# A change to a kernel

A Trainium2 kernel in Tile for eight cores. Each change is traced through the code before it is run; then its result is given, and at the end why.

## The inputs

From the reference program:

~~~python
kernel_name = 'mk_adj_resnorm_d4_adj_r2_60d617'
~~~

The reference program's inputs, by name, type and shape, before any split over the cores:

~~~text
x: bfloat16 [4096, 256]
adj: bfloat16 [4096, 4096]
L0_gnn_W1: bfloat16 [512, 256]
L0_gnn_b1: bfloat16 [256]
L0_gnn_W2: bfloat16 [512, 256]
L0_gnn_b2: bfloat16 [256]
L1_gnn_W: bfloat16 [8, 256, 32]
L1_gnn_b: bfloat16 [8, 32]
L2_gnn_W1: bfloat16 [128, 256]
L2_gnn_b1: bfloat16 [128]
L2_gnn_W2: bfloat16 [256, 128]
L2_gnn_b2: bfloat16 [256]
L3_gnn_W: bfloat16 [256, 256]
L3_gnn_b: bfloat16 [256]
~~~

## The kernel

This version passes the check below.

~~~python
import heapq
import concourse.bass as bass
from concourse import mybir
from concourse.libnrt import ArmIdentity, get_dma_mask_from_physical
from concourse.masks import make_identity
BF = mybir.dt.bfloat16
F32 = mybir.dt.float32
ACT = mybir.ActivationFunctionType
OP = mybir.AluOpType
R = 8
NT = 4
GROUP = [list(range(8))]
ARMS = 512
XW = 258
def input_shard_spec():
    return {"adj": (("core_a", "core_b", "hbm"), None)}
class Prog:
    def __init__(self):
        self.t = 0.0
        self.q = []
        self.n = 0
    def after(self, delay, fn):
        heapq.heappush(self.q, (self.t + delay, self.n, fn))
        self.n += 1
    def unit(self, dur, fn):
        while self.q and self.q[0][0] <= self.t + 1e-9:
            heapq.heappop(self.q)[2]()
        fn()
        self.t += dur
    def flush(self, upto=1e9):
        upto += self.t
        while self.q and self.q[0][0] <= upto:
            t, _, fn = heapq.heappop(self.q)
            self.t = max(self.t, t)
            fn()
def kernel(tc, ins, outs):
    nc = tc.nc
    out = outs[0]
    adj, x = ins["adj"], ins["x"]
    with (
        tc.sbuf_pool(name="res", bufs=1) as res,
        tc.sbuf_pool(name="tmp", bufs=5) as tmp,
        tc.psum_pool(name="agg", bufs=1) as aggp,
        tc.psum_pool(name="wps", bufs=2) as wpsp,
        tc.psum_pool(name="tps", bufs=2) as tpsp,
    ):
        def T(shape, dt, name, **kw):
            return res.tile(shape, dt, name=name, **kw)
        AT = [[T([128, 8, 256], BF, f"AT{h}_{c}") for c in range(4)] for h in range(2)]
        An = [T([128, 2, 1024], BF, f"An{h}") for h in range(2)]
        X = T([128, 32, XW], BF, "X", tag="X")
        xo = T([128, NT, 256], BF, "xo")
        W1 = T([128, 4, 256], BF, "W1")
        b1 = T([128, 256], BF, "b1")
        ident = T([128, 128], BF, "ident")
        ones = T([128, 128], BF, "ones")
        eps5 = T([128, 1], F32, "eps5")
        warm = T([128, 1], F32, "warm")
        FH = [T([128, R, XW], BF, f"FH{i}") for i in range(1, NT)]
        FH0 = [T([128, R, 128 + 2 * f], BF, f"FH0{f}") for f in range(2)]
        F1 = [T([128, R, 256], BF, f"F1{i}") for i in range(NT)]
        FU = [T([128, R, 128], BF, f"FU{i}") for i in range(NT)]
        F3 = [T([128, R, 256], BF, f"F3{i}") for i in range(1, NT)]
        F30 = [T([128, R, 128], BF, f"F30{f}") for f in range(2)]
        FO = [T([128, R, 256], BF, f"FO{i}") for i in range(NT)]
        bufs = FH0 + FH + F1 + FU + F30 + F3 + FO
        shared = {id(FH[1]): FH[2], id(F1[2]): F1[3]}
        slot, n_slots = {}, 0
        for b in bufs[:-NT]:
            slot[id(b)] = n_slots
            n_slots += id(b) not in shared
        fo_slot = [n_slots, n_slots, n_slots + 1, n_slots + 2, n_slots + 3]
        def blk(i, r, j):
            m = r * 4 + j
            return AT[i // 2][m // 8][:, m % 8, (i % 2) * 128:(i % 2 + 1) * 128]
        dr = T([128, NT, 2], F32, "dr")
        dg = T([128, NT, 2], F32, "dg")
        de = T([128, NT, 2], F32, "de")
        de2 = T([128, NT, 1], F32, "de2")
        sr = T([128, NT, 2], F32, "sr")
        zr = T([128, 256], BF, "zr")
        xr = T([128, 256], BF, "xr")
        sv = T([128, NT], F32, "sv")
        xT = [T([128, 2, 128], BF, f"xT{i}") for i in range(NT)]
        hT = [T([128, 2, 128], BF, f"hT{i}") for i in range(NT)]
        h = [T([128, XW], BF, f"h{i}") for i in range(NT)]
        xh = [T([128, 256], F32, f"xh{i}") for i in range(NT)]
        x1 = [T([128, 256], BF, f"x1{i}") for i in range(NT)]
        xb1 = [T([128, 256], F32, f"xb1{i}") for i in range(NT)]
        vbs = [T([128, 256], F32, f"vbs{i}") for i in range(NT)]
        ur = [T([128, 128], BF, f"ur{i}") for i in range(NT)]
        b1r = [T([128, 128], F32, f"b1r{i}") for i in range(NT)]
        z = [T([128, 256], F32, f"z{i}") for i in range(NT)]
        g3 = [T([128, 256], BF, f"g3{i}") for i in range(NT)]
        g30 = [T([128, 128], BF, f"g30{f}") for f in range(2)]
        xb3 = [T([128, 256], F32, f"xb3{i}") for i in range(NT)]
        W1T = T([128, 2, 128], BF, "W1T")
        W2T = T([128, 256], BF, "W2T")
        W3T = T([128, 2, 256], BF, "W3T")
        nb2 = T([128, 256], BF, "nb2")
        Wcc = T([128, 2, 256], BF, "Wcc")
        junk = T([128, 256], BF, "junk")
        vb2c = T([128, 256], F32, "vb2c")
        vb3c = T([128, 256], F32, "vb3c")
        bcc = T([128, 256], F32, "bcc")
        mm = nc.tensor.matmul
        V = nc.vector
        nc.vector.memset(b1[:], 0.0)
        nc.vector.memset(eps5[:], 1e-5)
        make_identity(nc, ident[:])
        nc.vector.memset(ones[:], 1.0)
        nc.vector.memset(X[:, :, 256:257], 1.0)
        with tc.manual_schedule():
            def rows(r0, n):
                return x[bass.ds(r0, n * 128), :].rearrange("(t p) f -> p t f", p=128)
            def ldx(eng, q):
                return eng.dma_start(out=X[:, q * 4:(q + 1) * 4, 0:256], in_=rows(q * 512, 4))
            def lda(hh, c, t0, t1):
                return nc.sync.dma_start(out=AT[hh][c][:, t0:t1], in_=adj[hh * 256:(hh + 1) * 256, c * 1024 + t0 * 128:c * 1024 + t1 * 128], transpose=True)
            def ldw(q):
                return nc.scalar.dma_start(out=W1[:, 2 * q:2 * q + 2], in_=ins["L0_gnn_W1"][q * 256:(q + 1) * 256, :].rearrange("(k p) f -> p k f", p=128))
            def behind(load, other):
                tc.add_manual_dep(load.ins, other.ins.name,
                                  mybir.DependencyInfo(mybir.DependencyClass.Sync, mybir.DependencyReason.DATA), reason="queue order")
            nc.scalar.dma_start(out=b1[0:1, :], in_=ins["L0_gnn_b1"].rearrange("(o f) -> o f", o=1))
            tr_ld, nat = [], []
            for hh in range(2):
                ldx(nc.sync, hh)
                nat.append(nc.sync.dma_start(out=An[hh][:], in_=adj[hh * 256:(hh + 1) * 256, 0:1024].rearrange("(a p) m -> p a m", p=128)))
            behind(nc.gpsimd.remote_dma_hostgen_rebase(), nat[0])
            for c in range(1, 4):
                for hh in range(2):
                    cuts = (0, 4, 8) if c == 3 else (0, 8)
                    for t0, t1 in zip(cuts, cuts[1:]):
                        tr_ld.append(lda(hh, c, t0, t1))
            behind(tr_ld[0], nat[0])
            pid = nc.scalar.partition_id()
            nc.scalar.dma_start(out=xo[:], in_=rows(pid * 512, 4))
            ldw(0)
            nc.scalar.activation(warm[:], eps5[:], ACT.Sqrt)
            cctx = tc.collective(replica_groups=GROUP, shared_outs=[b[:] for b in bufs], sems=n_slots + 4)
            cc = cctx.__enter__()
            held = []
            def bcast(buf, src, dst=None):
                sem = cc.sems[slot[id(buf)]]
                dst = buf[:] if dst is None else dst
                src = src if isinstance(src, bass.AP) else src[:]
                inc = cc.remote_dma_broadcast_einops(dst, src, remote_sem=sem, repeat="R p f -> S p R f")
                held.append((inc, dst))
                if id(buf) not in shared:
                    cc.wait_inc(sem, sum(n for n, _ in held), acquire=[d for _, d in held])
                    held.clear()
            P = Prog()
            def transp(dst, src_ap, nblk, copy=nc.scalar.copy):
                ps = tpsp.tile([128, nblk, 128], BF, name="tp", tag="tp")
                P.t += 0.066 * nblk
                for k in range(nblk):
                    nc.tensor.transpose(ps[:, k], src_ap[:, k * 128:(k + 1) * 128], ident[:])
                copy(dst, ps[:])
            def agg_ps(i):
                return aggp.tile([128, 512], F32, name=f"agg{i}")
            def evac(ps_ap, cols=256, parts=1):
                a = tmp.tile([128, cols], BF, name="ev", tag=f"ev{cols}")
                n = cols // parts
                for p in range(parts):
                    nc.scalar.copy(a[:, p * n:(p + 1) * n], ps_ap[:, p * n:(p + 1) * n])
                return a
            def wtile(dur=0.0):
                P.t += dur
                return wpsp.tile([128, 256], F32, name="w", tag="w")
            def moments(t):
                st = tmp.tile([128, 6], F32, name="st", tag="st")
                mv = tmp.tile([128, 2], F32, name="mv", tag="mv")
                V.bn_stats(st[:], t[:])
                V.bn_aggr(mv[:], st[:])
                return mv
            def rstd(var, scale=1.0, bias=None):
                sd = tmp.tile([128, 1], F32, name="sd", tag="sd")
                nc.scalar.activation(sd[:], var, ACT.Sqrt, scale=scale, bias=eps5[:] if bias is None else bias)
                V.reciprocal(sd[:], sd[:])
                return sd
            def std2(sd, q, sc, bi):
                nc.scalar.activation(sd[:, 0:1], q[:], ACT.Sqrt, scale=sc, bias=bi)
                nc.scalar.activation(sd[:, 1:2], q[:], ACT.Sqrt, bias=eps5[:])
            def variance(t):
                q = tmp.tile([128, 1], F32, name="q", tag="q")
                nc.scalar.activation(junk[:], t[:], ACT.Square, scale=1.0 / 16, accum_out=q[:])
                return q
            def norm(dst, t, mv, sd):
                V.tensor_scalar(dst, t[:], mv[:, 0:1], sd[:], op0=OP.subtract, op1=OP.mult)
            wu = tpsp.tile([128, 128], F32, name="wu", tag="tp")
            for _ in range(25):
                mm(wu[:], lhsT=ident[:], rhs=ident[:], start=True, stop=True)
            ps = [agg_ps(i) for i in range(2)]
            wpre = [wpsp.tile([128, 2, 256], F32, name="wpre", tag="w") for _ in range(2)]
            for i in range(NT):
                mm(wpre[i // 2][:, i % 2], lhsT=ones[:], rhs=b1[:], start=(i % 2 == 0), stop=False, skip_group_check=True)
            def l0a(i, c, rng=(0, 8)):
                for t in range(*rng):
                    mm(ps[i][:, 0:257], lhsT=AT[i // 2][c][:, t, (i % 2) * 128:(i % 2 + 1) * 128],
                       rhs=X[:, c * 8 + t, 0:257], start=(c == 0 and t == 0), stop=(c == 3 and t == 7))
            def pre0(i):
                for k in range(2):
                    mm(wpre[i // 2][:, i % 2], lhsT=xT[i][:, k], rhs=W1[:, k], start=False, stop=False, skip_group_check=True)
            def degs(pair):
                q = slice(pair[0], pair[0] + 2)
                for i in pair:
                    V.tensor_scalar_add(dg[:, i, 0:1], ps[i][:, 256:257], 1e-8)
                    V.tensor_scalar_add(dg[:, i, 1:2], ps[i][:, 256:257], 1.0)
                nz = tmp.tile([128, 2, 1], F32, name="nz", tag="nz")
                ez = tmp.tile([128, 2, 1], F32, name="ez", tag="ez")
                V.tensor_scalar(ez[:], dg[:, q, 1:2], 0.0, 1e30, op0=OP.is_equal, op1=OP.mult)
                V.tensor_scalar(nz[:], dg[:, q, 1:2], 0.0, None, op0=OP.not_equal)
                V.tensor_tensor(dg[:, q, 1:2], dg[:, q, 1:2], ez[:], op=OP.add)
                def root():
                    nc.scalar.activation(dr[:, q], dg[:, q], ACT.Sqrt)
                def fin():
                    V.reciprocal(dr[:, q], dr[:, q])
                    V.tensor_tensor(dr[:, q, 1:2], dr[:, q, 1:2], nz[:], op=OP.mult)
                    for i in pair:
                        V.tensor_copy(h[i][:, 256:257], dr[:, i, 1:2])
                return root, fin
            def tr0a(i, a, copy=nc.scalar.copy):
                aT = tmp.tile([128, 2, 128], BF, name="aT", tag="aT")
                transp(aT[:], a, 2, copy)
                return aT
            def m0a(i, aT):
                w = wpre[i // 2][:, i % 2]
                for k in range(2):
                    mm(w, lhsT=aT[:, k], rhs=W1[:, 2 + k], start=False, stop=(k == 1), skip_group_check=True)
            def h0a(i):
                w = wpre[i // 2][:, i % 2]
                if i:
                    V.tensor_scalar_max(h[i][:, 0:256], w, 0.0)
                    bcast(FH[i - 1], h[i])
                else:
                    V.tensor_scalar_max(h[0][:, 0:128], w[:, 0:128], 0.0)
                    bcast(FH0[0], h[0][:, 0:128])
                    V.tensor_scalar_max(h[0][:, 128:256], w[:, 128:256], 0.0)
            def dee(pair):
                q = slice(pair[0], pair[0] + 2)
                V.tensor_scalar(de[:, q], dg[:, q], 1e-5, None, op0=OP.mult)
                V.tensor_tensor(de2[:, q], de[:, q, 1:2], dg[:, q, 0:1], op=OP.mult)
                V.tensor_tensor(sr[:, q], dg[:, q], dr[:, q], op=OP.mult)
            def hx(i):
                transp(hT[i][:], h[i], 2)
                V.tensor_tensor(xh[i][:], xo[:, i], h[i][:, 0:256], op=OP.add)
            u = l0a
            for i in range(NT):
                V.memset(h[i][:, 257:258], 0.0)
            def c4(i, c):
                u(i, c, (0, 4))
                u(i + 1, c, (0, 4))
                u(i, c, (4, 8))
                u(i + 1, c, (4, 8))
            def xt(i):
                transp(xT[i][:], xo[:, i], 2, V.tensor_copy)
            def tp0(hh, g):
                if hh or g < 2:
                    pst = tpsp.tile([128, 2, 2, 128], BF, name="tp", tag="tp")
                else:
                    pst = aggp.tile([128, 2, 2, 256], BF, name=f"agg{g}")
                for t in range(2):
                    for a in range(2):
                        nc.tensor.transpose(pst[:, t, a, 0:128], An[hh][:, a, (2 * g + t) * 128:(2 * g + t + 1) * 128], ident[:])
                copy = V.tensor_copy if (g + hh) % 2 else nc.scalar.copy
                copy(AT[hh][0][:, 2 * g:2 * g + 2].rearrange("p t (a n) -> p t a n", a=2), pst[:, :, :, 0:128])
            def u2(i, g):
                u(i, 0, (2 * g, 2 * g + 2))
                u(i + 1, 0, (2 * g, 2 * g + 2))
            behind(ldx(nc.scalar, 2), nat[0])
            for g in range(4):
                tp0(0, g)
            behind(ldx(nc.gpsimd, 3), nat[1])
            for g in range(3):
                u2(0, g)
            tp0(1, 0)
            tp0(1, 1)
            u2(0, 3)
            ps += [agg_ps(i) for i in range(2, NT)]
            u2(2, 0)
            tp0(1, 2)
            u2(2, 1)
            tp0(1, 3)
            for q, t in ((4, 0), (5, 1), (6, 2), (7, 3)):
                behind(ldx(nc.scalar, q), tr_ld[t])
            behind(ldw(1), tr_ld[3])
            xt(0)
            u(2, 0, (4, 6))
            u(3, 0, (4, 6))
            xt(1)
            u(2, 0, (6, 8))
            u(3, 0, (6, 8))
            xt(2)
            pre0(0)
            xt(3)
            pre0(1)
            c4(0, 1)
            pre0(2)
            pre0(3)
            c4(2, 1)
            c4(0, 2)
            u(2, 2)
            u(3, 2)
            u(0, 3, (0, 4))
            u(1, 3, (0, 4))
            u(0, 3, (4, 8))
            a0 = evac(ps[0][:, 0:256])
            u(1, 3, (4, 8))
            a1 = evac(ps[1][:, 0:256])
            u(2, 3, (0, 1))
            aT0 = tr0a(0, a0, V.tensor_copy)
            u(2, 3, (1, 4))
            aT1 = tr0a(1, a1)
            m0a(0, aT0)
            h0a(0)
            root01, fin01 = degs((0, 1))
            u(2, 3, (4, 8))
            a2 = evac(ps[2][:, 0:256])
            root01()
            u(3, 3, (0, 3))
            m0a(1, aT1)
            fin01()
            bcast(FH0[1], h[0][:, 128:258])
            h0a(1)
            dee((0, 1))
            u(3, 3, (3, 6))
            aT2 = tr0a(2, a2)
            u(3, 3, (6, 8))
            a3 = evac(ps[3][:, 0:256])
            root23, fin23 = degs((2, 3))
            aTt = []
            def rest0():
                aTt.append(tr0a(3, a3))
                root23()
                fin23()
            def rest1():
                m0a(2, aT2)
                m0a(3, aTt[0])
                h0a(2)
                h0a(3)
                dee((2, 3))
            P.after(0.6, rest0)
            P.after(1.2, rest1)
            for i in range(NT):
                P.after(2.6 + 0.4 * i, lambda i=i: hx(i))
            WL = T([128, 32, XW], BF, "WL", tag="X")
            wl = WL[:].rearrange("p a b -> p (a b)")
            W2 = wl[:, 0:1024].rearrange("p (k f) -> p k f", k=4)
            Wc = wl[:, 1024:1536].rearrange("p (k h e) -> p k h e", k=2, h=8)
            Wcf = wl[:, 1024:1536].rearrange("p (k f) -> p k f", k=2)
            V1 = wl[:, 1536:1792]
            V2 = wl[:, 1792:2048]
            V3 = wl[:, 2048:2560].rearrange("p (k f) -> p k f", k=2)
            b2 = wl[:, 2560:2816]
            bc = wl[:, 2816:3072]
            vb1 = wl[:, 3072:3200]
            vb2 = wl[:, 3200:3456]
            vb3 = wl[:, 3456:3712]
            ld = nc.sync.dma_start
            ld(out=W2, in_=ins["L0_gnn_W2"].rearrange("(k p) f -> p k f", p=128))
            ld(out=b2, in_=ins["L0_gnn_b2"][:].partition_broadcast(128))
            ld(out=bc, in_=ins["L1_gnn_b"].rearrange("h e -> (h e)").partition_broadcast(128))
            for k in range(2):
                ld(out=Wc[:, k], in_=ins["L1_gnn_W"][:, k * 128:(k + 1) * 128, :].rearrange("h p e -> p h e"))
            ld(out=V1, in_=ins["L2_gnn_W1"][:, :])
            for k in range(2):
                ld(out=V2[:, k * 128:(k + 1) * 128], in_=ins["L2_gnn_W2"][k * 128:(k + 1) * 128, :])
            for k in range(2):
                ld(out=V3[:, k], in_=ins["L3_gnn_W"][k * 128:(k + 1) * 128, :])
            ld(out=vb1, in_=ins["L2_gnn_b1"][:].partition_broadcast(128))
            ld(out=vb2, in_=ins["L2_gnn_b2"][:].partition_broadcast(128))
            for k in range(2):
                ld(out=vb3[:, k * 128:(k + 1) * 128], in_=ins["L3_gnn_b"][k * 128:(k + 1) * 128].partition_broadcast(128))
            def centre(dst, src):
                st = tmp.tile([128, 6], F32, name="st", tag="st")
                mv = tmp.tile([128, 2], F32, name="mv", tag="mv")
                V.bn_stats(st[:], src)
                V.bn_aggr(mv[:], st[:])
                V.tensor_scalar(dst, src, mv[:, 0:1], None, op0=OP.subtract)
            def wprep():
                V.tensor_scalar(nb2[:], b2, -1.0, None, op0=OP.mult)
                for i in range(NT):
                    V.tensor_tensor(xh[i][:], xh[i][:], b2, op=OP.add)
            W2n = T([128, 256], BF, "W2n")
            W3n = T([128, 2, 256], BF, "W3n")
            def wc():
                for k in range(2):
                    centre(Wcc[:, k], Wcf[:, k])
                centre(bcc[:], bc)
            def w1t():
                transp(W1T[:], V1, 2)
                for i in range(NT):
                    V.tensor_scalar(b1r[i][:], vb1, dr[:, i, 1:2], None, op0=OP.mult)
            def w2t():
                transp(W2n[:].rearrange("p (k o) -> p k o", k=2), V2, 2)
                centre(W2T[:], W2n[:])
                centre(vb2c[:], vb2)
            def w3t(o):
                transp(W3n[:, :, o * 128:(o + 1) * 128], V3[:, o], 2)
                if o:
                    for k in range(2):
                        centre(W3T[:, k], W3n[:, k])
                    centre(vb3c[:], vb3)
            def stage(F, epi, kind, order):
                ps = [agg_ps(i) for i in range(NT)]
                dur = 0.265 if kind == "T1" else 0.53
                left = [2 * NT] * NT
                def unit(i, j, half):
                    first = left[i] == 2 * NT
                    last = left[i] == 1
                    if kind == "nat" and j == 0:
                        c = slice(128 * half, 128 + 129 * half)
                        for r in range(R):
                            mm(ps[i][:, c], lhsT=blk(i, r, j), rhs=FH0[half][:, r, 0:128 + half],
                               start=(first and r == 0), stop=False, skip_group_check=True)
                    elif kind == "T":
                        for r in range(R):
                            mm(ps[i][:, half * 128:(half + 1) * 128], lhsT=F(j, r, half), rhs=blk(i, r, j),
                               start=(first and r == 0), stop=(last and r == R - 1), skip_group_check=True)
                    else:
                        for r in range(4 * half, 4 * half + 4):
                            if kind == "nat":
                                mm(ps[i][:, 0:257], lhsT=blk(i, r, j), rhs=F[j - 1][:, r, 0:257],
                                   start=False, stop=(last and r == R - 1), skip_group_check=True)
                            else:
                                mm(ps[i][:, 0:128], lhsT=F[j][:, r], rhs=blk(i, r, j), start=(first and r == 0), stop=False)
                    left[i] -= 1
                for i, j, half in order:
                    P.unit(dur, lambda: unit(i, j, half))
                    if left[i] == 0:
                        epi(i, ps[i])
            I4 = range(NT)
            def halves(pairs):
                return [(i, j, q) for i, j in pairs for q in range(2)]
            ord22 = halves([(i, j) for j in (0, 1) for i in I4] + [(i, j) for i in I4 for j in (2, 3)])
            late0 = []
            def e0b(i, pst):
                a = evac(pst[:, 0:256])
                V.scalar_tensor_tensor(sv[:, i:i + 1], in0=pst[:, 256:257], scalar=dr[:, i, 1:2], in1=dr[:, i, 1:2], op0=OP.add, op1=OP.mult)
                aT = tmp.tile([128, 2, 128], BF, name="aT", tag="aT")
                w = wtile()
                def pre():
                    for k in range(2):
                        mm(w[:], lhsT=hT[i][:, k], rhs=W2[:, k], start=(k == 0), stop=False)
                def main():
                    for k in range(2):
                        mm(w[:], lhsT=aT[:, k], rhs=W2[:, 2 + k], start=False, stop=(k == 1))
                    t0 = tmp.tile([128, 256], F32, name="t0", tag="t0")
                    t = tmp.tile([128, 256], F32, name="t", tag="t")
                    V.tensor_tensor(t0[:], w[:], nb2[:], op=OP.max)
                    V.tensor_tensor(t[:], t0[:], xh[i][:], op=OP.add)
                    mv = moments(t)
                    def fin():
                        norm(x1[i][:], t, mv, rstd(mv[:, 1:2]))
                        bcast(F1[i], x1[i])
                        if i == NT - 1:
                            for n, fn in enumerate(late0):
                                P.after(0.8 * n, fn)
                    P.after(1.6, fin)
                    def res1():
                        xm = tmp.tile([128, 256], F32, name="xm", tag="xm")
                        centre(xm[:], x1[i][:])
                        V.tensor_tensor(xb1[i][:], xm[:], bcc[:], op=OP.add)
                    late0.append(res1)
                    late0.append(lambda: V.tensor_scalar(vbs[i][:], vb2c[:], sv[:, i:i + 1], None, op0=OP.mult))
                P.after(0, pre)
                def tr():
                    if i < NT - 1:
                        transp(aT[:], a, 2)
                    else:
                        ps = tpsp.tile([128, 2, 128], BF, name="tp", tag="tp")
                        P.t += 0.132
                        for k in range(2):
                            nc.tensor.transpose(ps[:, k], a[:, k * 128:(k + 1) * 128], ident[:])
                        for k in range(2):
                            nc.scalar.copy(aT[:, k], ps[:, k])
                P.after(0.6, tr)
                P.after(1.9 if i < NT - 1 else 1.4, main)
            P.after(5.0, wprep)
            P.after(5.5, wc)
            P.after(8.0, w1t)
            P.after(9.0, w2t)
            P.after(10.0, lambda: w3t(0))
            P.after(11.0, lambda: w3t(1))
            stage(FH, e0b, "nat", [(i, 0, q) for q in range(2) for i in I4] + ord22[8:])
            def e1(i, pst):
                a = evac(pst[:, 0:256], parts=2 if i > 1 else 1)
                t = tmp.tile([128, 256], BF, name="tb", tag="tb")
                tT = tmp.tile([128, 2, 128], BF, name="tT", tag="tT")
                def main():
                    w = wtile(0.263)
                    for k in range(2):
                        mm(w[:], lhsT=a[:, k * 128:(k + 1) * 128], rhs=Wcc[:, k], start=(k == 0), stop=(k == 1))
                    V.tensor_tensor(t[:], w[:], xb1[i][:], op=OP.add)
                    q = variance(t)
                    sd = tmp.tile([128, 2], F32, name="sd2", tag="sd2")
                    if i:
                        std2(sd, q, dg[:, i, 1:2], de[:, i, 1:2])
                    mains.append(i)
                    while late1:
                        late1.pop()()
                    def tr():
                        transp(tT[:], t, 2)
                        if i == 0:
                            std2(sd, q, dg[:, i, 1:2], de[:, i, 1:2])
                    def um():
                        V.reciprocal(sd[:], sd[:])
                        w = wtile(0.132)
                        for k in range(2):
                            mm(w[:, 0:128], lhsT=tT[:, k], rhs=W1T[:, k], start=(k == 0), stop=(k == 1))
                        V.scalar_tensor_tensor(ur[i][:], in0=w[:, 0:128], scalar=sd[:, 0:1], in1=b1r[i][:], op0=OP.mult, op1=OP.add)
                        bcast(FU[i], ur[i])
                        def res2():
                            V.scalar_tensor_tensor(z[i][:], in0=t[:], scalar=sd[:, 1:2], in1=vbs[i][:], op0=OP.mult, op1=OP.add)
                            if i == 0:
                                V.tensor_scalar(zr[:], z[0][:], sr[:, 0, 1:2], None, op0=OP.mult)
                        if i + 1 not in mains and i < NT - 1:
                            late1.append(res2)
                        else:
                            res2()
                    P.after(0.85, tr)
                    P.after(2.6 if 0 < i < NT - 1 else 2.0, um)
                P.after(0.5 if i else 0.6, main)
            late1, mains = [], []
            stage(lambda j, r, f: F1[j][:, r, f * 128:(f + 1) * 128], e1, "T", ord22)
            def e2(i, pst):
                mm(pst[:, 0:128], lhsT=ur[i][:], rhs=ident[:], start=False, stop=True)
                P.t += 0.066
                a = evac(pst[:, 0:128], 128)
                if i == 0:
                    P.t += 0.131
                    w = tpsp.tile([128, 256], F32, name="w0", tag="tp")
                    mm(w[:], lhsT=ident[:], rhs=zr[:], start=True, stop=False)
                else:
                    w = None
                def main():
                    q = tmp.tile([128, 1], F32, name="q", tag="q")
                    if i == 0:
                        P.t += 0.131
                        mm(w[:], lhsT=a[:], rhs=W2T[:], start=False, stop=True)
                        t = w
                    else:
                        wi = wtile(0.131)
                        mm(wi[:], lhsT=a[:], rhs=W2T[:], start=True, stop=True)
                        t = tmp.tile([128, 256], F32, name="t", tag="t")
                        V.scalar_tensor_tensor(t[:], in0=wi[:], scalar=dr[:, i, 1:2], in1=z[i][:], op0=OP.mult, op1=OP.add)
                    def sq():
                        nc.scalar.activation(junk[:], t[:], ACT.Square, scale=1.0 / 16, accum_out=q[:])
                    def fin():
                        sd = rstd(q[:], dg[:, i, 0:1], de[:, i, 0:1] if i else de2[:, 0])
                        if i:
                            V.tensor_scalar(g3[i][:], t[:], sd[:], None, op0=OP.mult)
                            bcast(F3[i - 1], g3[i])
                        else:
                            for f in range(2):
                                c = slice(f * 128, (f + 1) * 128)
                                V.tensor_scalar(g30[f][:], t[:, c], sd[:], None, op0=OP.mult)
                                bcast(F30[f], g30[f])
                        def late():
                            s3 = rstd(q[:], bias=None if i else de[:, 0, 1:2])
                            V.scalar_tensor_tensor(xb3[i][:], in0=t[:], scalar=s3[:], in1=vb3c[:], op0=OP.mult, op1=OP.add)
                            if i == NT - 1:
                                V.tensor_scalar(xr[:], xb3[i][:], sr[:, i, 0:1], None, op0=OP.mult)
                        P.after(4.5, late)
                    if i:
                        P.after(0.75, sq)
                    else:
                        sq()
                    P.after(1.3 if i else 0.2, fin)
                P.after(0.5 if i else 0.4, main)
            stage(FU, e2, "T1", ord22)
            outv = out.rearrange("(r t p) f -> t p r f", p=128, t=NT)
            SUB = [(0, 0, 128), (1, 0, 128), (2, 0, 128), (3, 0, 64), (3, 64, 64)]
            ps3 = [[agg_ps(k)] * 2 for k in range(NT)] + [[agg_ps(0), agg_ps(1)]]
            a3 = [tmp.tile([128, 2, 128], BF, name="a3", tag="a3") for _ in range(NT)]
            t3 = [tmp.tile([128, 256], F32, name="t", tag="t") for _ in range(NT)]
            left3 = [2 * NT] * 5
            fleft = [NT, NT]
            final = []
            def unit3(k, j, f):
                i, c0, n = SUB[k]
                if k < 4:
                    first, last = left3[k] == 2 * NT, left3[k] == 1
                else:
                    first, last = fleft[f] == NT, fleft[f] == 1
                    fleft[f] -= 1
                for r in range(R):
                    lhsT = F3[j - 1][:, r, f * 128:(f + 1) * 128] if j else F30[f][:, r]
                    mm(ps3[k][f][:, f * 128 + c0:f * 128 + c0 + n], lhsT=lhsT, rhs=blk(i, r, j)[:, c0:c0 + n],
                       start=(first and r == 0), stop=(last and r == R - 1), skip_group_check=True)
                left3[k] -= 1
            w4 = []
            def last_half(f):
                i, c0, n = SUB[4]
                if not w4:
                    w4.append(tpsp.tile([128, 256], F32, name="w4", tag="tp"))
                    mm(w4[0][:], lhsT=ident[:], rhs=xr[:], start=True, stop=False)
                nc.scalar.copy(a3[i][:, f, c0:c0 + n], ps3[4][f][:, f * 128 + c0:f * 128 + c0 + n])
            def last_mm(f):
                i, c0, n = SUB[4]
                mm(w4[0][0:c0 + n], lhsT=a3[i][:, f, 0:c0 + n], rhs=W3T[:, f], start=False, stop=(f == 1))
            def e3(k):
                i, c0, n = SUB[k]
                rows = slice(c0, c0 + n)
                fold = k == 4
                if fold:
                    last_half(1)
                else:
                    for f in range(2):
                        nc.scalar.copy(a3[i][:, f, rows], ps3[k][f][:, f * 128 + c0:f * 128 + c0 + n])
                def main():
                    if fold:
                        last_mm(1)
                        wi = w4[0]
                    else:
                        wi = wtile(0.263)
                        for f in range(2):
                            mm(wi[0:c0 + n], lhsT=a3[i][:, f, 0:c0 + n], rhs=W3T[:, f], start=(f == 0), stop=(f == 1))
                    q = tmp.tile([128, 1], F32, name="q", tag="q")
                    sd = tmp.tile([128, 1], F32, name="sd", tag="sd")
                    if fold:
                        t = wi[rows]
                    else:
                        t = t3[i][rows]
                        V.scalar_tensor_tensor(t, in0=wi[rows], scalar=dr[rows, i, 0:1], in1=xb3[i][rows], op0=OP.mult, op1=OP.add)
                    def fin():
                        nc.scalar.activation(junk[rows], t, ACT.Square, scale=1.0 / 16, accum_out=q[rows])
                        nc.scalar.activation(sd[rows], q[rows], ACT.Sqrt, bias=de[rows, i, 0:1] if fold else eps5[rows])
                        V.reciprocal(sd[rows], sd[rows])
                        V.tensor_scalar(FO[i][rows, 0], t, sd[rows], None, op0=OP.mult)
                        final.append((k, i, rows))
                    P.after(0.6, fin)
                P.after(0.5, main)
            ord3 = ([(k, 0, f) for f in range(2) for k in (0, 1, 2)]
                    + [(k, 1, f) for k in (0, 1) for f in range(2)]
                    + [(k, j, f) for k in (0, 1) for j in (2, 3) for f in range(2)]
                    + [(2, j, f) for j in (1, 2, 3) for f in range(2)]
                    + [(3, j, f) for j in I4 for f in range(2)]
                    + [(4, j, f) for f in range(2) for j in I4])
            P.flush(0.05)
            for k, j, f in ord3:
                P.unit(0.53 * SUB[k][2] / 128, lambda: unit3(k, j, f))
                if k == 4 and left3[4] == NT:
                    last_half(0)
                    P.after(0.5, lambda: last_mm(0))
                if left3[k] == 0:
                    e3(k)
            P.flush()
            place = {}
            for n in range(ARMS):
                one = ArmIdentity(n, n=ARMS)
                place[n // 128, one.logical] = one.pa
            for arm in tc.SwitchCoreId([mybir.EngineType.Pool, mybir.EngineType.SP], n=ARMS):
                first = arm.logical - arm.logical % R
                node = int(arm) // 128
                root = place[node, first]
                masks = [get_dma_mask_from_physical(place[node, first + r].phys, root.phys) for r in range(R)]
                if arm.logical == first:
                    inc = sum(m.bit_count() for m in masks[1:])
                    cc.wait_inc(cc.sems[fo_slot[0]], 2 * inc, acquire=[FO[i][rows] for _, i, rows in final[:2]])
                    for k, i, rows in final[2:]:
                        cc.wait_inc(cc.sems[fo_slot[k]], inc, acquire=[FO[i][rows]])
                    for k, i, rows in final:
                        nc.sync.dma_start(out=outv[i][rows], in_=FO[i][rows])
                else:
                    for k, i, rows in final:
                        cc.remote_dma(FO[i][rows, arm.logical % R], FO[i][rows, 0], remote_sem=cc.sems[fo_slot[k]],
                                      pid=root.pnc, routing_id=root.rid, dma_engine_mask=masks[arm.logical % R])
            cctx.__exit__(None, None, None)
~~~

## The check

Each version is built for the chip and then run in the instruction-level simulator with its race detector on. The run must end, and the outputs must be finite and agree with the reference within bounds. A version can fail by a data race, a semaphore race, a deadlock, NaN or inf, wrong values, a read of memory that it has not written, or a refusal by the build. The simulator fills memory that was never written with NaN and refuses most reads of bytes that still belong to an earlier tile. Tile gives a tile its slot at its first write; tiles of one tag take their slots in the order in which the code first writes them, while other ready work may be reordered; a deadlock over slots is found when the kernel is built.

## Change 1, to the kernel above

~~~diff
--- before.py
+++ after.py
@@ -83,7 +83,9 @@
         sv = T([128, NT], F32, "sv")
         xT = [T([128, 2, 128], BF, f"xT{i}") for i in range(NT)]
         hT = [T([128, 2, 128], BF, f"hT{i}") for i in range(NT)]
-        h = [T([128, XW], BF, f"h{i}") for i in range(NT)]
+        h = [T([128, 256], BF, f"h{i}") for i in range(NT)]
+        gl = [T([128, XW], BF, f"gl{i}") for i in range(NT)]
+        W2 = T([128, 4, 256], BF, "W2")
         xh = [T([128, 256], F32, f"xh{i}") for i in range(NT)]
         x1 = [T([128, 256], BF, f"x1{i}") for i in range(NT)]
         xb1 = [T([128, 256], F32, f"xb1{i}") for i in range(NT)]
@@ -128,6 +130,7 @@
                 ldx(nc.sync, hh)
                 nat.append(nc.sync.dma_start(out=An[hh][:], in_=adj[hh * 256:(hh + 1) * 256, 0:1024].rearrange("(a p) m -> p a m", p=128)))
             behind(nc.gpsimd.remote_dma_hostgen_rebase(), nat[0])
+            behind(ldx(nc.gpsimd, 3), nat[1])
             for c in range(1, 4):
                 for hh in range(2):
                     cuts = (0, 4, 8) if c == 3 else (0, 8)
@@ -218,7 +221,7 @@
                     V.reciprocal(dr[:, q], dr[:, q])
                     V.tensor_tensor(dr[:, q, 1:2], dr[:, q, 1:2], nz[:], op=OP.mult)
                     for i in pair:
-                        V.tensor_copy(h[i][:, 256:257], dr[:, i, 1:2])
+                        V.tensor_copy(gl[i][:, 256:257], dr[:, i, 1:2])
                 return root, fin
             def tr0a(i, a, copy=nc.scalar.copy):
                 aT = tmp.tile([128, 2, 128], BF, name="aT", tag="aT")
@@ -229,25 +232,32 @@
                 for k in range(2):
                     mm(w, lhsT=aT[:, k], rhs=W1[:, 2 + k], start=False, stop=(k == 1), skip_group_check=True)
             def h0a(i):
-                w = wpre[i // 2][:, i % 2]
+                V.tensor_scalar_max(h[i][:], wpre[i // 2][:, i % 2], 0.0)
+            def g0a(i):
+                w = tpsp.tile([128, 256], F32, name="g", tag="tp")
+                P.t += 0.263
+                for k in range(2):
+                    mm(w[:], lhsT=hT[i][:, k], rhs=W2[:, 2 + k], start=(k == 0), stop=(k == 1))
                 if i:
-                    V.tensor_scalar_max(h[i][:, 0:256], w, 0.0)
-                    bcast(FH[i - 1], h[i])
+                    nc.scalar.copy(gl[i][:, 0:256], w[:])
                 else:
-                    V.tensor_scalar_max(h[0][:, 0:128], w[:, 0:128], 0.0)
-                    bcast(FH0[0], h[0][:, 0:128])
-                    V.tensor_scalar_max(h[0][:, 128:256], w[:, 128:256], 0.0)
+                    nc.scalar.copy(gl[0][:, 0:128], w[:, 0:128])
+                    bcast(FH0[0], gl[0][:, 0:128])
+                    nc.scalar.copy(gl[0][:, 128:256], w[:, 128:256])
+            def pre(i):
+                P.t += 0.263
+                for k in range(2):
+                    mm(psb[i][:, 0:256], lhsT=hT[i][:, k], rhs=W2[:, k], start=(k == 0), stop=False, skip_group_check=True)
             def dee(pair):
                 q = slice(pair[0], pair[0] + 2)
                 V.tensor_scalar(de[:, q], dg[:, q], 1e-5, None, op0=OP.mult)
                 V.tensor_tensor(de2[:, q], de[:, q, 1:2], dg[:, q, 0:1], op=OP.mult)
                 V.tensor_tensor(sr[:, q], dg[:, q], dr[:, q], op=OP.mult)
             def hx(i):
-                transp(hT[i][:], h[i], 2)
-                V.tensor_tensor(xh[i][:], xo[:, i], h[i][:, 0:256], op=OP.add)
+                V.tensor_tensor(xh[i][:], xo[:, i], h[i][:], op=OP.add)
             u = l0a
             for i in range(NT):
-                V.memset(h[i][:, 257:258], 0.0)
+                V.memset(gl[i][:, 257:258], 0.0)
             def c4(i, c):
                 u(i, c, (0, 4))
                 u(i + 1, c, (0, 4))
@@ -271,7 +281,6 @@
             behind(ldx(nc.scalar, 2), nat[0])
             for g in range(4):
                 tp0(0, g)
-            behind(ldx(nc.gpsimd, 3), nat[1])
             for g in range(3):
                 u2(0, g)
             tp0(1, 0)
@@ -285,6 +294,7 @@
             for q, t in ((4, 0), (5, 1), (6, 2), (7, 3)):
                 behind(ldx(nc.scalar, q), tr_ld[t])
             behind(ldw(1), tr_ld[3])
+            nc.sync.dma_start(out=W2[:], in_=ins["L0_gnn_W2"].rearrange("(k p) f -> p k f", p=128))
             xt(0)
             u(2, 0, (4, 6))
             u(3, 0, (4, 6))
@@ -317,36 +327,54 @@
             root01, fin01 = degs((0, 1))
             u(2, 3, (4, 8))
             a2 = evac(ps[2][:, 0:256])
+            u(3, 3, (0, 2))
+            transp(hT[0][:], h[0], 2, V.tensor_copy)
+            m0a(1, aT1)
             root01()
-            u(3, 3, (0, 3))
-            m0a(1, aT1)
+            h0a(1)
+            u(3, 3, (2, 6))
+            g0a(0)
+            aT2 = tr0a(2, a2, V.tensor_copy)
+            u(3, 3, (6, 8))
             fin01()
-            bcast(FH0[1], h[0][:, 128:258])
-            h0a(1)
-            dee((0, 1))
-            u(3, 3, (3, 6))
-            aT2 = tr0a(2, a2)
-            u(3, 3, (6, 8))
+            bcast(FH0[1], gl[0][:, 128:258])
             a3 = evac(ps[3][:, 0:256])
+            psb = [agg_ps(i) for i in range(NT)]
+            transp(hT[1][:], h[1], 2)
+            pre(0)
+            m0a(2, aT2)
+            h0a(2)
+            g0a(1)
+            bcast(FH[0], gl[1])
+            aT3 = tr0a(3, a3, V.tensor_copy)
+            pre(1)
             root23, fin23 = degs((2, 3))
-            aTt = []
+            root23()
             def rest0():
-                aTt.append(tr0a(3, a3))
-                root23()
+                transp(hT[2][:], h[2], 2)
+                m0a(3, aT3)
+                h0a(3)
                 fin23()
             def rest1():
-                m0a(2, aT2)
-                m0a(3, aTt[0])
-                h0a(2)
-                h0a(3)
+                g0a(2)
+                pre(2)
+                bcast(FH[1], gl[2])
+            def rest2():
+                transp(hT[3][:], h[3], 2)
+                dee((0, 1))
                 dee((2, 3))
-            P.after(0.6, rest0)
-            P.after(1.2, rest1)
+            def rest3():
+                g0a(3)
+                pre(3)
+                bcast(FH[2], gl[3])
+            rest0()
+            P.after(0.5, rest1)
+            P.after(0.6, rest2)
+            P.after(1.2, rest3)
             for i in range(NT):
                 P.after(2.6 + 0.4 * i, lambda i=i: hx(i))
             WL = T([128, 32, XW], BF, "WL", tag="X")
             wl = WL[:].rearrange("p a b -> p (a b)")
-            W2 = wl[:, 0:1024].rearrange("p (k f) -> p k f", k=4)
             Wc = wl[:, 1024:1536].rearrange("p (k h e) -> p k h e", k=2, h=8)
             Wcf = wl[:, 1024:1536].rearrange("p (k f) -> p k f", k=2)
             V1 = wl[:, 1536:1792]
@@ -358,7 +386,6 @@
             vb2 = wl[:, 3200:3456]
             vb3 = wl[:, 3456:3712]
             ld = nc.sync.dma_start
-            ld(out=W2, in_=ins["L0_gnn_W2"].rearrange("(k p) f -> p k f", p=128))
             ld(out=b2, in_=ins["L0_gnn_b2"][:].partition_broadcast(128))
             ld(out=bc, in_=ins["L1_gnn_b"].rearrange("h e -> (h e)").partition_broadcast(128))
             for k in range(2):
@@ -403,7 +430,7 @@
                         centre(W3T[:, k], W3n[:, k])
                     centre(vb3c[:], vb3)
             def stage(F, epi, kind, order):
-                ps = [agg_ps(i) for i in range(NT)]
+                ps = psb if kind == "nat" else [agg_ps(i) for i in range(NT)]
                 dur = 0.265 if kind == "T1" else 0.53
                 left = [2 * NT] * NT
                 def unit(i, j, half):
@@ -413,7 +440,7 @@
                         c = slice(128 * half, 128 + 129 * half)
                         for r in range(R):
                             mm(ps[i][:, c], lhsT=blk(i, r, j), rhs=FH0[half][:, r, 0:128 + half],
-                               start=(first and r == 0), stop=False, skip_group_check=True)
+                               start=False, stop=False, skip_group_check=True)
                     elif kind == "T":
                         for r in range(R):
                             mm(ps[i][:, half * 128:(half + 1) * 128], lhsT=F(j, r, half), rhs=blk(i, r, j),
@@ -436,47 +463,24 @@
             ord22 = halves([(i, j) for j in (0, 1) for i in I4] + [(i, j) for i in I4 for j in (2, 3)])
             late0 = []
             def e0b(i, pst):
-                a = evac(pst[:, 0:256])
                 V.scalar_tensor_tensor(sv[:, i:i + 1], in0=pst[:, 256:257], scalar=dr[:, i, 1:2], in1=dr[:, i, 1:2], op0=OP.add, op1=OP.mult)
-                aT = tmp.tile([128, 2, 128], BF, name="aT", tag="aT")
-                w = wtile()
-                def pre():
-                    for k in range(2):
-                        mm(w[:], lhsT=hT[i][:, k], rhs=W2[:, k], start=(k == 0), stop=False)
-                def main():
-                    for k in range(2):
-                        mm(w[:], lhsT=aT[:, k], rhs=W2[:, 2 + k], start=False, stop=(k == 1))
-                    t0 = tmp.tile([128, 256], F32, name="t0", tag="t0")
-                    t = tmp.tile([128, 256], F32, name="t", tag="t")
-                    V.tensor_tensor(t0[:], w[:], nb2[:], op=OP.max)
-                    V.tensor_tensor(t[:], t0[:], xh[i][:], op=OP.add)
-                    mv = moments(t)
-                    def fin():
-                        norm(x1[i][:], t, mv, rstd(mv[:, 1:2]))
-                        bcast(F1[i], x1[i])
-                        if i == NT - 1:
-                            for n, fn in enumerate(late0):
-                                P.after(0.8 * n, fn)
-                    P.after(1.6, fin)
-                    def res1():
-                        xm = tmp.tile([128, 256], F32, name="xm", tag="xm")
-                        centre(xm[:], x1[i][:])
-                        V.tensor_tensor(xb1[i][:], xm[:], bcc[:], op=OP.add)
-                    late0.append(res1)
-                    late0.append(lambda: V.tensor_scalar(vbs[i][:], vb2c[:], sv[:, i:i + 1], None, op0=OP.mult))
-                P.after(0, pre)
-                def tr():
-                    if i < NT - 1:
-                        transp(aT[:], a, 2)
-                    else:
-                        ps = tpsp.tile([128, 2, 128], BF, name="tp", tag="tp")
-                        P.t += 0.132
-                        for k in range(2):
-                            nc.tensor.transpose(ps[:, k], a[:, k * 128:(k + 1) * 128], ident[:])
-                        for k in range(2):
-                            nc.scalar.copy(aT[:, k], ps[:, k])
-                P.after(0.6, tr)
-                P.after(1.9 if i < NT - 1 else 1.4, main)
+                t = tmp.tile([128, 256], F32, name="t", tag="t")
+                V.tensor_tensor(t[:], pst[:, 0:256], nb2[:], op=OP.max)
+                V.tensor_tensor(t[:], t[:], xh[i][:], op=OP.add)
+                mv = moments(t)
+                def fin():
+                    norm(x1[i][:], t, mv, rstd(mv[:, 1:2]))
+                    bcast(F1[i], x1[i])
+                    if i == NT - 1:
+                        for n, fn in enumerate(late0):
+                            P.after(0.8 * n, fn)
+                P.after(0.8, fin)
+                def res1():
+                    xm = tmp.tile([128, 256], F32, name="xm", tag="xm")
+                    centre(xm[:], x1[i][:])
+                    V.tensor_tensor(xb1[i][:], xm[:], bcc[:], op=OP.add)
+                late0.append(res1)
+                late0.append(lambda: V.tensor_scalar(vbs[i][:], vb2c[:], sv[:, i:i + 1], None, op0=OP.mult))
             P.after(5.0, wprep)
             P.after(5.5, wc)
             P.after(8.0, w1t)
~~~

### Trace

1. The hunks, in order.
- Tiles: `h[i]` shrinks from 258 to 256 columns. `gl[i]` (258 bf16) and a resident `W2` (`[128, 4, 256]` bf16) are new.
- `ldx(nc.gpsimd, 3)` moves up to just after `remote_dma_hostgen_rebase`.
- `degs` writes `dr` into `gl[i][:, 256:257]`.
- `h0a` only writes `h`. `g0a` computes `h @ W2[2:4]` in a tile of tag "tp", copies it to `gl`, and broadcasts `FH0[0]` for i = 0. `pre` puts `h @ W2[0:2]` into `psb[i]` (tag agg{i}). `hx` loses its transpose, and the memset moves to `gl`.
- `W2` is loaded on sync after the transposing loads.
- The layer-0 tail is reordered into `rest0` to `rest3`.
- The view of `W2` inside `WL`, and its load, go.
- `stage` uses `psb` for "nat", and its j = 0 matmuls have `start=False`.
- `e0b` drops evacuation, transpose, `wtile` and `t0`, and reads PSUM directly; `fin` comes after 0.8.

2. Algebra. Before, the result was `h W2a + (A h) W2b`; now it is `h W2a + A (h W2b)`, with the same row blocks, k = 0,1 and 2,3 of `"(k p) f -> p k f"`. The ReLU and bias still go through `max(w, -b2) + (xo + h + b2)`. The new rounding is of `h W2b` to bf16 before an fp32 sum, while the old rounding of the aggregate is gone. Nothing grows in error.

3. Who writes `gl` before each broadcast? Columns 0:256 come from ACT in `g0a`, 256 from `fin01`/`fin23`, and 257 from `V.memset(gl[i][:, 257:258], 0.0)`.
- i = 0: `bcast(FH0[0], gl[0][:, 0:128])` follows the first copy. `bcast(FH0[1], gl[0][:, 128:258])` follows `g0a(0)` and `fin01()`, with 130 columns against a buffer of 130.
- i = 1: `g0a(1)` and `fin01` come before `bcast(FH[0], gl[1])`.
- i = 2, 3: `fin23()` in `rest0` comes before `rest1` and `rest3`.
All bytes are written under that name first.

4. Semaphores. Is the held/shared sequence disturbed? The order stays FH0[0], FH0[1], FH[0], FH[1], FH[2]. FH[1] shares FH[2]'s slot and is held until FH[2]'s wait, which takes both counts. F1 still goes 0, 1, 2, 3 because each `fin` runs 0.8 after its `e0b`, and those are at least 2.12 apart. The counts match.

5. Do `pre(2)` and `pre(3)` come before the j = 0 matmuls, which no longer carry a start? Let T be `P.t` after `rest0()`. The events are `rest1` at T+0.5, `rest2` at T+0.6 and `rest3` at T+1.2.
- Unit 0, (0,0,0), at T: no event is due; `pre(0)` was issued inline. The clock becomes T+0.53.
- Unit 1, (1,0,0): `rest1` runs (`g0a(2)`, `pre(2)`), clock T+1.056. `rest2` is then due (transpose of `h[3]`), clock T+1.188. `rest3` at 1.2 is not due. The unit uses `psb[1]`, started inline; clock T+1.718.
- Unit 2, (2,0,0): `rest3` runs first (`g0a(3)`, `pre(3)`). `psb[2]` is started already.
- Unit 3, (3,0,0): `psb[3]` is started.
The margin is one unit, but the clock is Python arithmetic and so fixed.

6. Column 256 never sees a start of its own. The start of `pre(i)` covers columns 0:256. The Trainium skill's PSUM page says such a matmul clears the bits of the whole 2 KiB bank on the quadrants it writes, and that a flagless matmul overwrites where the bit is clear. M is 128, so all four quadrants are cleared. The half-1 unit writes 128:257: columns 128:256 add to `pre`, column 256 overwrites at r = 0 and accumulates after. Half 0 adds on 0:128. Later units cover 0:257, and the last has the stop. Nothing else opens a group in that bank.

7. Slots of the agg tags. `psb[0]` is first written in `pre(0)`; the last readers of old `ps[0]` are `a0` and `degs((0, 1))`, both earlier. The same holds for `psb[1]`. For 2 and 3 the readers are `a2`, `a3` and `degs((2, 3))`, issued before `rest0`; `pre(2)` and `pre(3)` come later. Creating `psb` early does not matter, since the slot is taken at first write. Stage "T" writes agg0 next, after `e0b(0)` read it inline. No cycle.

8. The "tp" tag with two slots: each `g0a` tile and each transpose tile is written and copied out within its own function, so no older tile waits for a later instruction. "w": the two `wpre` tiles last until `h0a(1)` and `h0a(3)`; the next user is `wtile` in `e1`. "aT" now needs four tiles against five.

9. `e0b` now reads `nb2` and `xh` at once rather than 1.4 to 1.9 later. Are they ready? `e0b(0)` follows 20 units, at least 10.6 after T. `hx` is due by T+3.8 and `wprep` at T+5.0, in that order. Both are issued before, so `xh` already contains b2.

10. The "mv" ring has five slots, and `mv` of `e0b` is held until `fin`. Could the centres of `w2t` and `w3t` pile up in that window? Unit index 19 begins no earlier than 19 × 0.53 + 1.184 = 11.25, past the 11.0 of `w3t(1)`. All centres are issued before `e0b(0)`. `res1` centres run only after the last `fin`. No pile-up.

11. `late0` starts at `fin(3)`, 0.8 into stage "T", and ends by about 6.4 plus small bumps. `xb1` and `vbs` are read by `e1` after about 10.6. `vb2c` and `bcc` were made during "nat". The broadcast of `F1[3]` at 0.8 precedes its first reader, (0,3).

12. Operand rules. `V.tensor_tensor(t[:], pst[:, 0:256], nb2[:], op=OP.max)` has one PSUM input. The in-place add into `t` has the same start and layout. `nc.scalar.copy` reads PSUM and writes bf16 to SBUF. `W2[:, 2 + k]` is `[128, 256]` moving data in SBUF. All are legal.

13. Memory. `gl` adds 2064 bytes and `W2` 2048 per partition, `h` loses 32, and tag "t0" (5 × 1024 bytes) disappears. Use falls.

14. DMAs. `W2` has its own tile, written before `g0a(0)` in program order, so the matmul waits for the load. `WL` columns 0:1024 stay unwritten, and no view reads them. `ldx(nc.gpsimd, 3)` now precedes the entry to the collective; it still follows the rebase, `nat` has both entries, and it waits only on `nat[1]`, which needs nothing from Pool. What the rebase does to Pool's ring is not printed.

15. Engine order: `m0a(1)` writes one half of the `wpre[0]` bank after `h0a(0)` read the other, and Tile orders same-bank accesses within a tensor. `rest2` reads `h[3]` after `h0a(3)` in `rest0`. Both `dee` calls follow both `fin` calls, and their results are first used in `e1`.

16. Weighing: no fault was found. The riskiest access is the startless accumulation into `psb[2]` and `psb[3]`, closed by `P.after(0.5, rest1)` and `P.after(1.2, rest3)` falling due before units 2 and 3, and by the start in `pre`. A smaller uncertainty remains with the moved Pool load and unseen collective setup. The forecast is that the version passes.

Verdict before the run: it passes the check (chance of passing: 85 in 100).

### Result

The version passed the check.

## Why change 1 passed

A near version read memory that it had not written, or went out of bounds:

~~~text
concourse.bass_interp.WorkerFailure: Worker process crashed during simulation: 1 (exit code 1), 2 (exit code 1), 3 (exit code 1), 4 (exit code 1), 5 (exit code 1), 6 (exit code 1), 7 (exit code 1), 8 (exit code 1)
Worker 1 raised RuntimeError: Attempt to read data for sbuf tensor W2_173 (id: 70) accessed memory that's uninitialized
(The other workers' errors are in this exception's `raised`, and on stderr.)
~~~

From that version to this one:

~~~diff
--- before.py
+++ after.py
@@ -295,4 +295,5 @@
                 behind(ldx(nc.scalar, q), tr_ld[t])
             behind(ldw(1), tr_ld[3])
+            nc.sync.dma_start(out=W2[:], in_=ins["L0_gnn_W2"].rearrange("(k p) f -> p k f", p=128))
             xt(0)
             u(2, 0, (4, 6))
@@ -386,5 +387,4 @@
             vb3 = wl[:, 3456:3712]
             ld = nc.sync.dma_start
-            ld(out=W2[:], in_=ins["L0_gnn_W2"].rearrange("(k p) f -> p k f", p=128))
             ld(out=b2, in_=ins["L0_gnn_b2"][:].partition_broadcast(128))
             ld(out=bc, in_=ins["L1_gnn_b"].rearrange("h e -> (h e)").partition_broadcast(128))
~~~

The easiest place to break was the new resident `W2`, whose first use moved ahead of the old load. `g0a(0)` runs inline before the `u(3, 3, (6, 8))` that precedes `fin01()`, and reads `rhs=W2[:, 2 + k]`. `pre(0)`, `g0a(1)` and `pre(1)` also run before the code reaches `ld = nc.sync.dma_start`. The line that keeps this right is `nc.sync.dma_start(out=W2[:], in_=ins["L0_gnn_W2"]...)`, placed after `behind(ldw(1), tr_ld[3])` and so before every one of these reads.

The near version loaded the tile only with `ld(out=W2[:], ...)` after `ld = nc.sync.dma_start`. A load written after a read gives that read no earlier write to wait for, and its run stopped with "sbuf tensor W2_173 ... accessed memory that's uninitialized". The reader is likely a matmul of `g0a(0)`; the message names only the tensor. The two versions differ in nothing but the load's place. The deciding rule is Tile's tracking of accesses as the code issues them; the message shows the result of breaking it.

The startless accumulation also holds. `pre(2)` and `pre(3)` are issued before units 2 and 3, and on trn2 the start in `pre` clears the whole bank's bits, as the Trainium skill's PSUM page states, so column 256 is overwritten first.

The trace in hindsight. Step 14 closed the risk that the near run exposes: `W2` is "written before `g0a(0)` in program order, so the matmul waits for the load". Step 16 ranked the startless accumulation as riskiest instead; steps 5 and 6 close that correctly, with the clock at 1.056, 1.188 and 1.718 on recount.

Step 13 is false in "`h` loses 32": four tiles each lose two bf16 columns, 4 × 2 × 2 = 16 bytes. Use still falls, since 2064 + 2048 − 16 − 5120 is −1024 before padding.

Step 14 left open what the rebase does to Pool's ring, which is not printed. The pass settles the moved load for the build and the simulator only; the chip was not run.

To carry over. When a change makes a weight's first read earlier, check that its load is issued before that read in program order, counting inline calls separately from deferred ones; Tile orders a read only behind writes already issued.
